# A change to a kernel

A Trainium2 kernel in raw Bass. Each change is traced through the code before it is run; then its result is given, and at the end why.

## The inputs

From the reference program:

~~~python
kernel_name = 'mk_metaformer_d1_conv_nchw128_r2_545e35'
_drawn_inputs = setup_inputs
def setup_inputs(seed: int=0):
    np.random.seed(seed)
    _w = jnp.asarray
    def _rec_inputs():
        import jax
        import jax.numpy as jnp
        _gk = jax.random.key(seed)
        x = -0.000125 + 0.9999 * jax.random.normal(jax.random.fold_in(_gk, 1), (4, 64, 128, 128), jnp.float32)
        return x
    x = _rec_inputs()
    def _L0_conv_setup():
        import jax, jax.numpy as jnp
        import numpy as np
        def _conv1x1(x, W, b):
            return jnp.einsum('oc,bchw->bohw', W, x) + b[None, :, None, None]
        key = jax.random.key(seed)
        ks = jax.random.split(key, 9)
        B, Cin, H, W = (4, 64, 128, 128)
        Ck, Cv = (64, 64)
        s = 0.02
        return {'x': jax.random.normal(ks[0], (B, Cin, H, W), dtype=jnp.float32), 'Wk': jax.random.normal(ks[1], (Ck, Cin), dtype=jnp.float32) * s, 'bk': jax.random.normal(ks[2], (Ck,), dtype=jnp.float32) * s, 'Wq': jax.random.normal(ks[3], (Ck, Cin), dtype=jnp.float32) * s, 'bq': jax.random.normal(ks[4], (Ck,), dtype=jnp.float32) * s, 'Wv': jax.random.normal(ks[5], (Cv, Cin), dtype=jnp.float32) * s, 'bv': jax.random.normal(ks[6], (Cv,), dtype=jnp.float32) * s, 'Wr': jax.random.normal(ks[7], (Cin, Cv), dtype=jnp.float32) * s, 'br': jax.random.normal(ks[8], (Cin,), dtype=jnp.float32) * s, 'head_count': 8}
    _L0_conv_all = _L0_conv_setup()
    _L0_conv_in = {k: v for k, v in _L0_conv_all.items() if k in ('Wk', 'bk', 'Wq', 'bq', 'Wv', 'bv', 'Wr', 'br')}
    del _L0_conv_all
    def _L0_ffn_setup():
        import jax, jax.numpy as jnp
        import numpy as np
        B, N, D, C, E, K = (8, 4096, 64, 64, 8, 2)
        key = jax.random.key(seed)
        k0, k1, k2 = jax.random.split(key, 3)
        x = jax.random.normal(k0, (B, N, D), dtype=jnp.float32)
        router_w = jax.random.normal(k1, (D, E), dtype=jnp.float32) * 0.05
        router_b = jnp.zeros((E,), dtype=jnp.float32)
        expert_w = jax.random.normal(k2, (E, D, C), dtype=jnp.float32) * (1.0 / np.sqrt(D))
        expert_b = jnp.zeros((E, C), dtype=jnp.float32)
        return {'x': x, 'router_w': router_w, 'router_b': router_b, 'expert_w': expert_w, 'expert_b': expert_b}
    _L0_ffn_all = _L0_ffn_setup()
    _L0_ffn_in = {k: v for k, v in _L0_ffn_all.items() if k in ('router_w', 'router_b', 'expert_w', 'expert_b')}
    del _L0_ffn_all
    return {'x': x, 'L0_conv_Wk': _L0_conv_in['Wk'], 'L0_conv_bk': _L0_conv_in['bk'], 'L0_conv_Wq': _L0_conv_in['Wq'], 'L0_conv_bq': _L0_conv_in['bq'], 'L0_conv_Wv': _L0_conv_in['Wv'], 'L0_conv_bv': _L0_conv_in['bv'], 'L0_conv_Wr': _L0_conv_in['Wr'], 'L0_conv_br': _L0_conv_in['br'], 'L0_ffn_router_w': _L0_ffn_in['router_w'], 'L0_ffn_router_b': _L0_ffn_in['router_b'], 'L0_ffn_expert_w': _L0_ffn_in['expert_w'], 'L0_ffn_expert_b': _L0_ffn_in['expert_b']}
def setup_inputs(seed=0):
    import zlib
    import numpy as np
    out = dict(_drawn_inputs(seed))
    spreads = {'L0_ffn_router_b': (0.0, 0.1), 'L0_ffn_expert_b': (0.0, 0.295)}
    factors = {'L0_conv_br': 3.255}
    for name, (base, spread) in spreads.items():
        noise = np.random.default_rng([zlib.crc32(name.encode()), seed]).standard_normal(out[name].shape)
        drawn = base * np.exp(spread * noise) if base else spread * noise
        out[name] = jnp.asarray(drawn.astype(out[name].dtype))
    for name, factor in factors.items():
        out[name] = (out[name] * factor).astype(out[name].dtype)
    return out
~~~

## The kernel

This version passes the check below. Parts that the changes do not touch are left out, as marked.

~~~python
from contextlib import ExitStack
import numpy as np
import concourse.bass as bass
from concourse import mybir
ALU = mybir.AluOpType
ACT = mybir.ActivationFunctionType
AX_X = mybir.AxisListType.X
F32 = mybir.dt.float32
F16 = mybir.dt.float16
BF16 = mybir.dt.bfloat16
P = 128
BATCH, C, HW = 4, 64, 128 * 128
HEADS = 8
E = 8
S = 2
NT = 512
NJ = NT // P
TPB = HW // (S * NT)
TILES = BATCH * TPB
GR = NJ * S
SE = S * E
# ... lines 22 to 26 left out
QUAD = 4
QUADS = TPB // QUAD
QJ, QG = QUAD * NJ, QUAD * GR
PAIRS = E // 2
AHEAD_STEPS = 6
AHEAD = 2
NLG = SE + S
def constants():
    eye = np.eye(P, dtype=np.float32)
    half = np.arange(P) // C
    same = (half[:, None] == half[None, :]).astype(np.float32)
    centre = eye - same / C
# ... lines 39 to 46 left out
    first = np.broadcast_to(np.arange(E, 0, -1, dtype=np.float32), (P, E))
# ... lines 48 to 50 left out
    bias_rows = np.zeros((P, P), np.float32)
    for k in range(2, KIND):
        bias_rows[:SE, k * SE:(k + 1) * SE] = np.eye(SE)
    f32 = np.concatenate([eye, centre, same, heads, parts, first, means, bias_rows, both], axis=1)
# ... lines 55 to 61 left out
    return np.ascontiguousarray(f32), sel.reshape(P, CHUNKS * P), np.eye(P, dtype=np.float16)
def metaformer_block(nc, x, Wk, bk, Wq, bq, Wv, bv, Wr, br, router_w, router_b, expert_w, expert_b,
                     const32, const_sel, const_eye, out):
    x_t = x.rearrange("b c h w -> b c (h w)").rearrange("b c (s i n) -> b s c i n", s=S, n=NT)
    o_t = out.rearrange("b c h w -> b c (h w)").rearrange("b c (s i n) -> b s c i n", s=S, n=NT)
    with ExitStack() as ctx:
# ... lines 68 to 73 left out
        eye, centre, same_half, same_head, part_scale, first_wins, half_mean, bias_rows, add_halves = (
            k32[:, sum(widths[:i]):sum(widths[:i + 1])] for i in range(len(widths)))
        same_head, bias_rows = same_head[0:C, :], bias_rows[0:SE, :]
# ... lines 77 to 79 left out
        w_cen = sb("w_cen", [P, 3, P])
        w_mean = sb("w_mean", [P, 3])
        wk_bd = sb("wk_bd", [P, P])
        wq_bd = sb("wq_bd", [P, P])
# ... lines 84 to 87 left out
        bk_rows = sb("bk_rows", [P, NT // C, C], BF16)
# ... lines 89 to 94 left out
        rw_nat = sb("rw_nat", [P, P])
        rw_bd = sb("rw_bd", [P, P])
        ew_nat = sb("ew_nat", [P, E // 2, C])
        ew = sb("ew", [P, E // 2, C])
        eb_in = sb("eb_in", [SE, P])
        eb_nat = sb("eb_nat", [P, P])
# ... lines 101 to 103 left out
        xin = sb("xin", [P, 2, NT])
        xT = sb("xT", [P, 2, NT])
        sq = sb("sq", [P, 2, NT])
        stat = sb("stat", [P, 7, GR])
        xnT = sb("xnT", [P, 2, NJ, P + 1])
        xn = sb("xn", [P, 2, NT])
        keys = sb("keys", [P, 2, NT])
        kept = sb("kept", [P, TPB * NT])
# ... lines 112 to 117 left out
        x1 = sb("x1", [P, 2, NT])
        sq_half = sb("sq_half", [P, 2, GR, C // 2])
        lg = sb("lg", [P, TPB * NJ, NLG])
        ssq = sb("ssq", [P, TPB, GR])
        bstat = sb("bstat", [P, 5, TPB * GR])
        gstat = sb("gstat", [P, 6, QG])
        gl = sb("gl", [P, QG, E])
# ... lines 125 to 129 left out
        x1d = sb("x1d", [P, 2, S, NT])
        grows = sb("grows", [P, 2, NT], F16)
        gbs = sb("gbs", [P, PAIRS, NT])
        z = sb("z", [P, CHUNKS, NT])
        osb = sb("osb", [P, 2, NT])
        bank = [ctx.enter_context(nc.psum_tensor(f"bank{i}", [P, NT], F32)) for i in range(8)]
        bA, bB, bC, bD, bE, bF, bG, bH = bank
        attn_bank = [bB, bD]
        gb_bank = [[bC, bE], [bF, bG]]
        out_bank = [bH, bA]
# ... lines 140 to 146 left out
        set_pe = sem("set_pe")
# ... lines 148 to 159 left out
        q_ready = sem("q_ready")
# ... lines 161 to 173 left out
        dev_done = sem("dev_done")
# ... lines 175 to 177 left out
        low_done = sem("low_done")
# ... lines 179 to 186 left out
        out_done = sem("out_done")
        stored = [sem(f"stored{i}") for i in range(2)]
        credit = {norm_done: 2, sum_done: 2, q_ready: 2, lg_ready: 2, x1_kept: 2, x1_done: 2, ssq_done: 2, half_summed: 2,
                  out_done: 2, grows_done: 2, xT_squared: 1, xn_copied: 1, k_done: 1, q_done: 1, x1_squared: 1,
                  lg_copied: 1, gT_ready: 1, stored[0]: 16, stored[1]: 16,
                  z_dve: PAIRS, gb_copied: PAIRS, z_pool: PAIRS, prod_done: CHUNKS, gb_ready[0]: 2 * PAIRS, low_done: 2}
        credit = {s.name: n for s, n in credit.items()}
        N_FIN_PE, N_FIN_DVE, N_STAT, N_DEV = 4, 6, 9, 7
# ... lines 195 to 197 left out
        def done(eng, signal, n, more=0):
            eng.wait_ge(signal, n + (more + credit.get(signal.name, 0)))
# ... lines 200 to 206 left out
        def _(sp):
# ... lines 208 to 210 left out
            def spread(i, u):
                for s in range(S):
                    for d in range(2):
                        sp.dma_start(x1d[C * d:C * d + C, u, s, :],
                                     kept[C * s:C * s + C, bass.ds(i * NT, NT)]).then_inc(x1d_in[u], 16)
# ... lines 216 to 223 left out
            for s in range(S):
                rows = slice(C * s, C * s + C)
# ... lines 226 to 228 left out
            for s in range(S):
                rows = slice(C * s, C * s + C)
# ... lines 231 to 237 left out
            def batch(b, has_next):
# ... lines 239 to 258 left out
                with sp.Fori(0, TPB // 2 - 1) as pair:
                    i = 2 * pair
                    for u in range(2):
# ... lines 262 to 265 left out
                        done(sp, out_done, t + 1)
                        store(b, i + u, u)
                for u in range(2):
# ... lines 269 to 271 left out
                    done(sp, out_done, b * TPB + TPB - 1 + u)
# ... lines 273 to 279 left out
            for u in range(2):
                done(sp, stored[u], 16 * S * TILES // 2)
        def over_experts(a):
            return a.unsqueeze(2).to_broadcast([P, QG, E])
        def by_half(a):
# ... lines 285 to 291 stand in the diff
            return g2[:, :, kind, :].unsqueeze(2).to_broadcast([P, QJ, copies, SE])
        @block.gpsimd
        def _(pool):
            for tile in (w_nat, rw_nat, eb_in):
                pool.memset(tile[:], 0.0).then_inc(cleared, 1)
            give_credit(pool, z_pool, half_summed)
            pool.wait_ge(cleared, 3)
            for s in range(S):
                rows = slice(C * s, C * s + C)
                pool.dma_start(w_nat[0:C, 2, rows], Wv).then_inc(weights_by_pool, 16)
                pool.dma_start(rw_nat[rows, E * s:E * s + E], router_w).then_inc(weights_by_pool, 16)
                pool.dma_start(ew_nat[rows, :, :], expert_w.rearrange("(p a) d c -> a d p c", a=2)[s]
                               ).then_inc(weights_by_pool, 16)
                pool.dma_start(eb_in[E * s:E * s + E, rows], expert_b).then_inc(weights_by_pool, 16)
            pool.dma_start(w_nat[0:C, 3, 0:C], Wr).then_inc(weights_by_pool, 16)
            def products(b, i, u):
                t = b * TPB + i + u
                pool.wait_ge(x1d_in[u], b * (32 * TPB) + i * 32 + 64)
                for j in range(PAIRS):
# ... lines 311 to 313 left out
                    pool.tensor_tensor(z[:, c, :], gbs[:, j, :], x1d[:, u, 1, :], ALU.mult).then_inc(z_pool, 1)
# ... lines 315 to 326 left out
        def _(act):
            give_credit(act, x1_kept, grows_done, gb_copied, xT_squared, xn_copied, k_done, q_done, x1_squared, low_done)
            def take_x(t, u):
                act.wait_ge(xT_ready, t + 1)
                done(act, norm_done, t, -1)
                nc.scalar.copy(xT[:, u, :], bD[:, :]).then_inc(xT_copied, 1)
                nc.scalar.activation(sq[:, u, :], bD[:, :], ACT.Square, scale=C ** -0.5).then_inc(xT_squared, 1)
            def root(t):
                act.wait_ge(stat_own, t * N_STAT + 6)
                nc.scalar.activation(stat[:, 6, :], stat[:, 3, :], ACT.Sqrt).then_inc(norm_own, 1)
            def take_xn(t, u):
                act.wait_ge(xn_ready, t + 1)
                done(act, q_ready, t, -1)
                nc.scalar.copy(xn[:, u, :], bB[:, :]).then_inc(xn_copied, 1)
            def batch(b, has_next):
                t0 = b * TPB
                def take_kq(i, u):
                    t = t0 + i + u
                    act.wait_ge(k_ready, t + 1)
# ... lines 346 to 352 stand in the diff
                    for u in range(2):
                        take_x(t0 + i + u + 2, u)
                        take_kq(i, u)
                        root(t0 + i + u + 2)
                        take_xn(t0 + i + u + 1, 1 - u)
# ... lines 358 to 360 left out
                def keep(i, u):
# ... lines 362 to 364 left out
                    nc.scalar.copy(kept[:, bass.ds((i + u) * NT, NT)], x1[:, u, :]).then_inc(x1_kept, 1)
                    act.wait_ge(x1T_ready, t + 1)
                    done(act, half_summed, t, -1)
                    nc.scalar.activation(sq[:, u, :], bA[:, :], ACT.Square, scale=C ** -0.5).then_inc(x1_squared, 1)
                    done(act, lg_ready, t + 1)
# ... lines 370 to 377 stand in the diff
                    n = b * QUADS + q
                    act.wait_ge(gate_dve, n * N_GATE + 9)
                    nc.scalar.activation(gex[:, :, :], gd[:, 0], ACT.Exp).then_inc(exp_done, 1)
                    nc.scalar.activation(gstat[:, 5, :], gstat[:, 2, :], ACT.Exp).then_inc(exp_done, 1)
                def high(q):
                    n = b * QUADS + q
                    act.wait_ge(gate_dve, n * N_GATE + 19)
                    done(act, gT_ready, n * (QUAD // 2))
                    for kind, k0, copies in ((0, 0, 1), (1, 2, 3)):
                        nc.scalar.copy(gT_kinds(k0, copies), gate_copies(kind, copies)).then_inc(high_done, 1)
                def low(q):
                    n = b * QUADS + q
                    act.wait_ge(gate_dve, n * N_GATE + 20)
                    for kind, k0, copies in ((0, 1, 1), (1, 5, 3)):
                        nc.scalar.activation(gT_kinds(k0, copies), gate_copies(kind, copies), ACT.Copy,
                                             scale=1.0 / LO).then_inc(low_done, 1)
                def gate_rows(h, u):
# ... lines 395 to 397 left out
                    nc.scalar.copy(grows[:, u, :], bB[:, u * (NT // 2):(u + 1) * (NT // 2)].bitcast(F16)
                                   ).then_inc(grows_done, 1)
                def copy_gates(t, *js):
                    for j in js:
                        act.wait_ge(gb_ready[1], t * PAIRS + j + 1)
                        done(act, z_pool, t * PAIRS, j + 1 - PAIRS)
                        nc.scalar.copy(gbs[:, j, :], gb_bank[1][j % 2][:, :]).then_inc(gb_copied, 1)
                with act.Fori(0, QUAD // 2) as pair:
                    for u in range(2):
                        keep(2 * pair, u)
# ... lines 408 to 415 stand in the diff
                    if i == TPB - 2:
                        low(0)
# ... lines 418 to 454 stand in the diff
            take_xn(0, 0)
            root(1)
            act.wait_ge(weights_in, 16 * N_LOADS)
            with act.Fori(0, BATCH - 1) as b:
# ... lines 459 to 461 left out
        def _(dve):
            n_set = [0]
            def then(ins, wait=True):
                n_set[0] += 1
                ins.then_inc(set_dve, 1)
                if wait:
                    dve.wait_ge(set_dve, n_set[0])
            def newton(out, root, variance, work):
                return [lambda: dve.scalar_tensor_tensor(work[0], root, -0.5, root, ALU.mult, ALU.mult),
                        lambda: dve.tensor_tensor(work[1], work[0], variance, ALU.mult),
                        lambda: dve.scalar_tensor_tensor(out, work[1], 1.5, root, ALU.add, ALU.mult)]
            def sum_x(t, u):
# ... lines 474 to 478 left out
                dve.scalar_tensor_tensor(stat[:, 1, :], stat[:, 0, :], 1.0 / C ** 2, stat[:, 0, :],
                                         ALU.mult, ALU.mult).then_inc(stat_own, 1)
            def vary_x(t, u):
# ... lines 482 to 491 left out
            def measure_x(t, u):
                sum_x(t, u)
                vary_x(t, u)
            def normalise(t, u):
                own = t * N_STAT
                dve.wait_ge(norm_own, t + 1)
                for k, step in enumerate(newton(stat[:, 5, :], stat[:, 6, :], stat[:, 4, :], (stat[:, 0, :], stat[:, 1, :]))):
                    if k:
                        dve.wait_ge(stat_own, own + 6 + k)
                    step().then_inc(stat_own, 1)
                dve.wait_ge(stat_own, own + N_STAT)
                done(dve, sum_done, t, -1)
                dve.tensor_tensor(xnT[:, u, :, 0:P].rearrange("p j (s c) -> p j s c", s=S),
                                  xT[:, u, :].rearrange("p (j s c) -> p j s c", j=NJ, s=S),
                                  stat[:, 5, :].rearrange("p (j s) -> p j s", s=S).unsqueeze(3)
                                  .to_broadcast([P, NJ, S, C]), ALU.mult).then_inc(norm_done, 1)
            give_credit(dve, norm_done, x1_done, ssq_done, out_done, z_dve, lg_copied)
            then(dve.memset(ones16[:, :], 1.0), False)
            then(dve.memset(zeros16[:, :], 0.0), False)
            then(dve.memset(bk_rows[:, :, :], 0.0), False)
            then(dve.memset(xnT[:, :, :, :], 1.0), False)
            then(dve.memset(att[:, :], 0.0))
            for u in range(2):
                measure_x(u, u)
                normalise(u, u)
            dve.wait_ge(identity_in, 16)
            def less_mean(k, rows, width):
                then(dve.tensor_reduce(w_mean[0:rows, k:k + 1], w_nat[0:rows, k, 0:width], AX_X, ALU.add))
                then(dve.tensor_scalar(w_mean[0:rows, k:k + 1], w_mean[0:rows, k:k + 1], -1.0 / C, None, ALU.mult))
                if k < 2:
                    then(dve.scalar_tensor_tensor(w_cen[:, k, :], same_half, w_mean[:, k:k + 1], w_nat[:, k, :],
                                                  ALU.mult, ALU.add))
                else:
                    then(dve.tensor_scalar(w_cen[0:C, k, :], w_nat[0:C, k, :], w_mean[0:C, k:k + 1], None, ALU.add))
# ... lines 526 to 533 left out
            then(dve.tensor_copy(bk_part[0:1, 0, :], bk_row[0:1, 0, :]))
            then(dve.tensor_tensor(bk_row[0:1, 1, :], bk_row[0:1, 0, :], bk_part[0:1, 0, :], ALU.subtract))
            then(dve.tensor_copy(bk_part[0:1, 1, :], bk_row[0:1, 1, :]))
            then(dve.tensor_tensor(bk_row[0:1, 2, :], bk_row[0:1, 1, :], bk_part[0:1, 1, :], ALU.subtract))
            for k in range(3):
# ... lines 539 to 554 stand in the diff
            then(dve.tensor_tensor(eb_left[:, 1, :], eb_left[:, 0, :], eb_part[:, 1, :], ALU.subtract))
            then(dve.tensor_copy(eb_part[:, 2, :], eb_left[:, 1, :]))
            then(dve.tensor_scalar(eb_left[:, 0, :], eb_part[:, 0, :], part_scale[:, 0:1], None, ALU.mult))
            then(dve.scalar_tensor_tensor(eb_left[:, 1, :], eb_part[:, 1, :], part_scale[:, 1:2],
                                          eb_left[:, 0, :], ALU.mult, ALU.add))
            then(dve.scalar_tensor_tensor(eb_rows[:, :], eb_part[:, 2, :], part_scale[:, 2:3],
                                          eb_left[:, 1, :], ALU.mult, ALU.add))
            assert n_set[0] == N_SET_DVE
            def batch(b, has_next):
                t0 = b * TPB
                with dve.Fori(0, TPB // 2 - 1) as pair:
                    for u in range(2):
                        t = t0 + 2 * pair + u + 2
                        measure_x(t, u)
                        normalise(t, u)
# ... lines 570 to 573 left out
                dve.tensor_tensor(sT_sb[:, :], bF[:, 0:P], same_half, ALU.mult).then_inc(fin_dve, 1)
                dve.wait_ge(fin_pe, pe_f + 2)
                dve.scalar_tensor_tensor(ctx_sb[:, :], bv_row[:, :], s_sb[:, P:P + 1], bG[:, 0:C],
                                         ALU.mult, ALU.add).then_inc(fin_dve, 1)
                dve.wait_ge(fin_pe, pe_f + 3)
                dve.tensor_tensor(ctxT_sb[:, :], bF[0:C, 0:P], same_head, ALU.mult).then_inc(fin_dve, 1)
# ... lines 580 to 588 left out
                    dve.scalar_tensor_tensor(x1[:, u, :], attn_bank[u][:, :], br_col[:, 0:1], xin[:, u, :],
                                             ALU.add, ALU.add).then_inc(x1_done, 1)
                def measure(t, i, u, *between):
                    for step in between:
                        step()
# ... lines 594 to 602 stand in the diff
                        def run():
                            if k[0] == 4:
                                dve.wait_ge(dev_root, n + 1)
                            elif k[0]:
                                dve.wait_ge(dev_done, n * N_DEV + k[0])
                            else:
                                done(dve, ssq_done, t0 + tiles.stop)
                                done(dve, lg_copied, t0 + tiles.stop)
                            k[0] += 1
                            fn().then_inc(dev_done, 1)
                        return run
                    steps = [
                        lambda: dve.tensor_tensor(bstat[:, 0, g].rearrange("p (a s) -> p a s", s=S), mean, mean,
                                                  ALU.mult),
                        lambda: dve.tensor_tensor(bstat[:, 1, g], ssq[:, tiles, :].rearrange("p t g -> p (t g)"),
                                                  bstat[:, 0, g], ALU.subtract),
                        lambda: dve.tensor_scalar(bstat[:, 2, g], bstat[:, 1, g], 0.0, EPS_FFN, ALU.max, ALU.add),
                        lambda: dve.reciprocal(bstat[:, 0, g], bstat[:, 2, g]),
                        *newton(bstat[:, 3, g], bstat[:, 4, g], bstat[:, 2, g], (bstat[:, 1, g], bstat[:, 0, g]))]
                    assert len(steps) == N_DEV
                    return [step(fn) for fn in steps]
                def gate_steps(q, part, issued=0):
                    n = b * QUADS + q
                    own = n * N_GATE
                    first = first_wins.unsqueeze(1).to_broadcast([P, QG, E])
                    kinds = g2[:, :, :, :].rearrange("p a k (s e) -> p a k s e", s=S)
                    over_dev = by_half(over_experts(bstat[:, 3, bass.ds(q * QG, QG)]))
                    k = [issued]
                    def step(fn):
                        def run():
                            if k[0]:
                                dve.wait_ge(gate_dve, own + k[0])
                            k[0] += 1
                            fn().then_inc(gate_dve, 1)
                        return run
                    def choose():
                        dve.wait_ge(exp_done, n * 2 + 2)
                        return dve.tensor_tensor(gl[:, :, :], gex[:, :, :], gk[:, 0], ALU.mult)
                    def left():
                        dve.wait_ge(high_done, n * 2 + 2)
                        return dve.tensor_tensor(g2[:, :, :, :], g2[:, :, :, :],
# ... lines 644 to 650 stand in the diff
                                                 .rearrange("p a (s e) -> p a s e", s=S), over_dev, ALU.mult)
                    def tied(j):
                        return lambda: dve.scalar_tensor_tensor(gk[:, j], gd[:, j], 0.0, first, ALU.is_ge, ALU.mult)
                    def lowest(j):
                        return lambda: dve.tensor_reduce(gstat[:, 1, :], gk[:, j], AX_X, ALU.max)
                    def mask(j):
                        return lambda: dve.tensor_tensor(gk[:, j], gk[:, j], over_experts(gstat[:, 1, :]),
                                                         ALU.is_equal)
                    steps = [
                        scale,
                        lambda: dve.tensor_tensor(gl[:, :, :], gl[:, :, :],
                                                  rb_row[:, :].unsqueeze(1).to_broadcast([P, QG, E]), ALU.add),
                        lambda: dve.tensor_reduce(gstat[:, 0, :], gl[:, :, :], AX_X, ALU.max),
                        lambda: dve.tensor_tensor(gd[:, 0], gl[:, :, :], over_experts(gstat[:, 0, :]), ALU.subtract),
                        tied(0), lowest(0), mask(0),
                        lambda: dve.scalar_tensor_tensor(gd[:, 1], gk[:, 0], -BIG, gd[:, 0], ALU.mult, ALU.add),
                        lambda: dve.tensor_reduce(gstat[:, 2, :], gd[:, 1], AX_X, ALU.max),
                        lambda: dve.tensor_tensor(gd[:, 1], gd[:, 1], over_experts(gstat[:, 2, :]), ALU.subtract),
                        tied(1), lowest(1), mask(1),
                        lambda: dve.tensor_tensor(gk[:, 0], gk[:, 0], gk[:, 1], ALU.add),
                        choose,
                        lambda: dve.tensor_scalar(gstat[:, 3, :], gstat[:, 5, :], 1.0, None, ALU.add),
                        lambda: dve.reciprocal(gstat[:, 4, :], gstat[:, 3, :]),
                        lambda: dve.tensor_tensor(kinds[:, :, 1], by_half(gl[:, :, :]),
                                                  by_half(over_experts(gstat[:, 4, :])), ALU.mult),
                        lambda: dve.tensor_tensor(kinds[:, :, 0], kinds[:, :, 1], over_dev, ALU.mult),
                        left]
                    assert len(steps) == N_GATE
                    return [step(fn) for fn in steps]
                def product(h, u, j, *between):
                    t = t0 + h * 2 + u
                    if j == 0:
                        dve.wait_ge(x1d_in[u], b * (32 * TPB) + h * 64 + 64)
                    c = j * S
                    done(dve, gb_ready[0], t * PAIRS + j + 1)
                    done(dve, prod_done, t * CHUNKS, c + 1 - CHUNKS)
                    dve.tensor_tensor(z[:, c, :], gb_bank[0][j % 2][:, :], x1d[:, u, 0, :],
                                      ALU.mult).then_inc(z_dve, 1)
                    for step in between:
                        step()
                def result(h, u, *between):
# ... lines 692 to 694 left out
                    dve.tensor_tensor(osb[:, u, :], out_bank[u][:, :], kept[:, bass.ds(h * (2 * NT) + u * NT, NT)],
                                      ALU.add).then_inc(out_done, 1)
                    for step in between:
                        step()
                def rest_of_tile(h, u, steps):
                    product(h, u, 2, *steps[0])
                    product(h, u, 3, *steps[1])
                    product(h + u, 1 - u, 0, *steps[2])
                    result(h, u, *steps[3])
                    product(h + u, 1 - u, 1, *steps[4])
                residual(0, 0)
                with dve.Fori(0, QUAD // 2) as pair:
                    i = 2 * pair
# ... lines 708 to 728 stand in the diff
                    g = [now[4:5], now[5:7], now[7:8], now[8:9], now[9:10]]
                    rest_of_tile(2 * q, 1, g)
                    g = [now[10:12], now[12:13], now[13:14], [], []]
                    rest_of_tile(2 * q + 1, 0, g)
# ... lines 733 to 748 stand in the diff
            batch(BATCH - 1, False)
        @block.tensor
        def _(pe):
            def turned(dst, src, identity, step=P):
                for j in range(NJ):
                    ins = pe.transpose(dst[:, j * P:(j + 1) * P], src[:, j * step:j * step + P], identity)
                return ins
            give_credit(pe, sum_done, q_ready, lg_ready, prod_done, gT_ready, gb_ready[0])
            def turn_x(b, h, u):
                pe.wait_ge(x_in[u], b * (32 * TPB) + h * 32 + 32)
                done(pe, xT_squared, b * TPB + h * 2 + u)
                turned(bD, xin[:, u, :], eye).then_inc(xT_ready, 1)
            def turn_back(t, u):
                done(pe, norm_done, t + 1)
                done(pe, xn_copied, t)
                for j in range(NJ):
                    ins = pe.transpose(bB[:, j * P:(j + 1) * P], xnT[:, u, j, 0:P], eye)
                ins.then_inc(xn_ready, 1)
            def batch(b, has_next):
                t0 = b * TPB
                def keys_queries(t, u):
                    done(pe, xn_copied, t + 1)
                    done(pe, k_done, t)
                    pe.matmul(bC[:, :], ones16[:, :], bk_rows[:, :, :].rearrange("p g c -> p (g c)"),
                              start=True, stop=False, skip_group_check=True)
                    for j in range(NJ):
                        ins = pe.matmul(bC[:, j * P:(j + 1) * P], xn[:, u, j * P:(j + 1) * P], wk_bd[:, :],
# ... lines 776 to 789 stand in the diff
                    for u in range(2):
                        t = t0 + i + u
                        turn_x(b, pair + 1, u)
                        keys_queries(t, u)
                        turn_back(t + 1, 1 - u)
# ... lines 795 to 797 left out
                turn_back(t + 1, 1)
# ... lines 799 to 805 left out
                pe.transpose(bF[:, 0:P], s_sb[:, 0:P], eye).then_inc(fin_pe, 1)
# ... lines 807 to 813 left out
                def attend(t, i, u):
                    done(pe, x1_done, t, -1)
                    pe.matmul(attn_bank[u][:, :], att[:, :], kept[:, bass.ds(i * NT, NT)],
                              start=True, stop=True).then_inc(attn_ready, 1)
                def route(t, u):
                    done(pe, x1_done, t + 1)
                    done(pe, x1_squared, t)
                    turned(bA, x1[:, u, :], eye).then_inc(x1T_ready, 1)
                    done(pe, lg_copied, t)
                    for j in range(NJ):
                        ins = pe.matmul(bC[:, j * P:(j + 1) * P], x1[:, u, j * P:(j + 1) * P], rw_bd[:, :],
# ... lines 825 to 830 stand in the diff
                    for u in range(2):
                        attend(t0 + i + u + 1, i + u + 1, 1 - u)
                        route(t0 + i + u, u)
                attend(t0 + TPB - 1, TPB - 1, 1)
                for u in range(2):
                    route(t0 + TPB - 2 + u, u)
                def turn_gates(h, odd):
                    if not odd:
                        done(pe, low_done, b * (2 * QUADS) + h + 2)
                    done(pe, grows_done, t0 + h * 2)
                    for j in range(2 * NJ):
                        ins = pe.transpose(bB[:, j * C:(j + 1) * C].bitcast(F16), gT[:, 2 * NJ * odd + j, :],
                                           eye16[:, :])
                    ins.then_inc(gT_ready, 1)
# ... lines 845 to 850 left out
                def experts(h, u, has_next=True, beside={}):
                    t = t0 + h * 2 + u
                    done(pe, out_done, t, -1)
                    pe.matmul(out_bank[u][:, :], eb_rows[:, :], grows[:, u, :], start=True, stop=False,
                              skip_group_check=True)
                    for j in range(PAIRS):
                        if j in beside:
                            beside[j]()
                        for s in (1, 0):
                            if j + AHEAD < PAIRS:
                                broadcast(t, u, j + AHEAD, s)
                            elif has_next:
                                broadcast(t + 1, 1 - u, j + AHEAD - PAIRS, s)
                        for s in range(S):
                            done(pe, z_done[s], t * PAIRS + j + 1)
                            pe.matmul(out_bank[u][C * s:C * s + C, :], ew[:, j, :], z[:, j * S + s, :], start=False,
                                      stop=(j == PAIRS - 1), skip_group_check=True).then_inc(prod_done, 1)
# ... lines 868 to 870 left out
                turn_gates(0, 0)
                for j in range(AHEAD):
                    for s in (1, 0):
                        broadcast(t0, 0, j, s)
                with pe.Fori(0, QUADS - 1) as q:
                    for odd in range(2):
                        h = 2 * q + odd
# ... lines 878 to 889 stand in the diff
            pe.wait_ge(identity_in, 16)
            for u in range(2):
# ... lines 892 to 907 stand in the diff
            batch(BATCH - 1, False)
_INS = ['x', 'L0_conv_Wk', 'L0_conv_bk', 'L0_conv_Wq', 'L0_conv_bq', 'L0_conv_Wv', 'L0_conv_bv', 'L0_conv_Wr',
        'L0_conv_br', 'L0_ffn_router_w', 'L0_ffn_router_b', 'L0_ffn_expert_w', 'L0_ffn_expert_b']
_OUTS = [((BATCH, C, 128, 128), 'float32')]
def kernel(**inputs):
# ... lines 913 to 930 left out
~~~

## The check

Each version is built for the chip and then run in the instruction-level simulator with its race detector on. The run must end, and the outputs must be finite and agree with the reference within bounds. A version can fail by a data race, a semaphore race, a deadlock, NaN or inf, wrong values, a read of memory that it has not written, or a refusal by the build. The simulator fills memory that was never written with NaN and refuses most reads of bytes that still belong to an earlier tile. The race detector takes semaphore waits and drains, with what follows from them, as order. Queue order serves between TensorE's matmuls and transposes, except in the row-tile case below; on another engine it does not order a compute instruction's write after an earlier compute instruction's read, whatever the distance. It also counts as data races, when nothing orders them, two engines on one PSUM bank and 32-partition quadrant, reads included; two matmuls from different row tiles of one tiling mode into one bank and quadrant; and two Pool instructions in which different Q7 cores both read or both write the same 16 partitions, the cores being counted from each operand's start partition. A wait on an engine's compute instruction covers its earlier compute instructions. Most reads of SBUF or PSUM bytes last written under another tensor's name are refused, padding included.

## Change 1, to the kernel above

~~~diff
--- before.py
+++ after.py
@@ -285,7 +285,10 @@
             return a.rearrange("p (a s) e -> p a s e", s=S)
         def of_channels(a):
             return a.rearrange("p (g c) -> p g c", c=C)
-        part_groups = [slice(0, QUAD * GR), slice(QUAD * GR, TPB * GR)]
+        part_tiles = [slice(0, QUAD), slice(QUAD, 2 * QUAD), slice(2 * QUAD, TPB)]
+        PARTS = len(part_tiles)
+        def part_groups(part):
+            return slice(part_tiles[part].start * GR, part_tiles[part].stop * GR)
         def gT_kinds(k0, copies):
             return gT[:, :, k0 * SE:(k0 + copies) * SE].rearrange("p a (k r) -> p a k r", k=copies)
         def gate_copies(kind, copies):
@@ -346,7 +349,7 @@
                     done(act, sum_done, t, -1)
                     nc.scalar.activation(keys[:, u, :], bC[:, :], ACT.Relu).then_inc(k_done, 1)
                     done(act, q_ready, t + 1)
-                    nc.scalar.activation(kept[:, bass.ds((i + u) * NT, NT)], bA[:, :], ACT.Relu,
+                    nc.scalar.activation(kept[:, bass.ds((i + u) * NT, NT)], bH[:, :], ACT.Relu,
                                          bias=bq_col[:, 0:1]).then_inc(q_done, 1)
                 with act.Fori(0, TPB // 2 - 1) as pair:
                     i = 2 * pair
@@ -370,8 +373,8 @@
                     nc.scalar.copy(lg[:, bass.ds((i + u) * NJ, NJ), :],
                                    bC[:, :].rearrange("p (j n) -> p j n", j=NJ)[:, :, 0:NLG]).then_inc(lg_copied, 1)
                 def dev_roots(part):
-                    g = part_groups[part]
-                    n = 2 * b + part
+                    g = part_groups(part)
+                    n = PARTS * b + part
                     act.wait_ge(dev_done, n * N_DEV + 4)
                     nc.scalar.activation(bstat[:, 4, g], bstat[:, 0, g], ACT.Sqrt).then_inc(dev_root, 1)
                 def exponent(q):
@@ -408,8 +411,11 @@
                 dev_roots(0)
                 for i in range(QUAD, TPB):
                     keep(i - i % 2, i % 2)
-                    if i == QUAD + 5:
+                    if i == 2 * QUAD:
+                        dev_roots(1)
+                    if i == 2 * QUAD + 1:
                         exponent(0)
+                    if i == TPB - 4:
                         nc.scalar.activation(table_out[:, 0:1], bq_col[:, :], ACT.Sqrt, scale=0.0)
                     if i == TPB - 3:
                         high(0)
@@ -418,37 +424,36 @@
                 gate_rows(0, 0)
                 gate_rows(0, 1)
                 copy_gates(t0, 0, 1)
-                dev_roots(1)
+                dev_roots(2)
                 nc.scalar.activation(table_out[:, 1:2], bq_col[:, :], ACT.Exp, scale=0.0)
-                def pair_of_tiles(h, high=lambda: None, low=lambda: None, exponent=lambda: None):
+                def pair_of_tiles(h, first=lambda: None, second=lambda: None, third=lambda: None):
                     t = t0 + h * 2
                     copy_gates(t, 2, 3)
-                    high()
+                    first()
                     copy_gates(t + 1, 0, 1)
-                    low()
+                    second()
                     copy_gates(t + 1, 2)
-                    exponent()
+                    third()
                     gate_rows(h + 1, 0)
                     copy_gates(t + 1, 3)
                     copy_gates(t + 2, 0, 1)
                     gate_rows(h + 1, 1)
                 with act.Fori(0, QUADS - 1) as q:
-                    pair_of_tiles(2 * q, exponent=lambda: exponent(q + 1))
-                    pair_of_tiles(2 * q + 1, high=lambda: high(q + 1), low=lambda: low(q + 1))
-                pair_of_tiles(TPB // 2 - 2)
+                    pair_of_tiles(2 * q, third=lambda: exponent(q + 1))
+                    pair_of_tiles(2 * q + 1, first=lambda: high(q + 1), second=lambda: low(q + 1))
+                h, t, n = TPB // 2 - 2, t0 + TPB - 2, t0 + TPB
                 if not has_next:
-                    copy_gates(t0 + TPB - 2, 2, 3)
-                    copy_gates(t0 + TPB - 1, 0, 1, 2, 3)
+                    pair_of_tiles(h)
+                    copy_gates(t, 2, 3)
+                    copy_gates(t + 1, 0, 1, 2, 3)
                 else:
-                    t, n = t0 + TPB - 2, t0 + TPB
-                    take_x(n, 0)
+                    pair_of_tiles(h, second=lambda: take_x(n, 0), third=lambda: root(n))
+                    take_x(n + 1, 1)
                     copy_gates(t, 2, 3)
-                    root(n)
-                    copy_gates(t + 1, 0, 1)
-                    take_x(n + 1, 1)
-                    copy_gates(t + 1, 2, 3)
                     root(n + 1)
+                    copy_gates(t + 1, 0, 1, 2)
                     take_xn(n, 0)
+                    copy_gates(t + 1, 3)
             take_x(0, 0)
             root(0)
             take_x(1, 1)
@@ -539,16 +544,16 @@
                 then(dve.tensor_copy(bk_rows[32 * k:32 * k + 1, :, :],
                                      bk_row[0:1, k, :].unsqueeze(1).to_broadcast([1, NT // C, C])), False)
             dve.wait_ge(set_pe, 1)
-            then(dve.tensor_copy(wk_bd[:, :], bA[:, 0:P]), False)
-            then(dve.tensor_copy(wq_bd[:, :], bA[:, P:2 * P]))
+            then(dve.tensor_copy(wk_bd[:, :], bH[:, 0:P]), False)
+            then(dve.tensor_copy(wq_bd[:, :], bH[:, P:2 * P]))
             assert n_set[0] == N_SET_KEYS
             dve.wait_ge(set_pe, 2)
             then(dve.tensor_copy(wvT[:, :], bG[:, 0:C]), False)
             then(dve.tensor_copy(wrT[0:C, :], bG[0:C, C:P]), False)
             then(dve.tensor_copy(ew[:, :, :].rearrange("p a c -> p (a c)"), bF[:, 0:E // 2 * C]), False)
-            then(dve.tensor_copy(rw_bd[:, :], bH[:, P:2 * P]))
+            then(dve.tensor_copy(rw_bd[:, :], bA[:, P:2 * P]))
             then(dve.tensor_copy(rw_bd[:, SE:NLG], half_mean))
-            then(dve.tensor_copy(eb_nat[:, :], bH[:, 0:P]))
+            then(dve.tensor_copy(eb_nat[:, :], bA[:, 0:P]))
             then(dve.tensor_copy(eb_part[:, 0, :], eb_nat[:, :]))
             then(dve.tensor_tensor(eb_left[:, 0, :], eb_nat[:, :], eb_part[:, 0, :], ALU.subtract))
             then(dve.tensor_copy(eb_part[:, 1, :], eb_left[:, 0, :]))
@@ -594,9 +599,9 @@
                     done(dve, half_summed, t + 1)
                     dve.tensor_reduce(ssq[:, i + u, :], sq_half[:, u], AX_X, ALU.add).then_inc(ssq_done, 1)
                 def deviations(part):
-                    g = part_groups[part]
-                    tiles = slice(0, QUAD) if part == 0 else slice(QUAD, TPB)
-                    n = 2 * b + part
+                    g = part_groups(part)
+                    tiles = part_tiles[part]
+                    n = PARTS * b + part
                     mean = lg[:, tiles.start * NJ:tiles.stop * NJ, SE:NLG]
                     k = [0]
                     def step(fn):
@@ -644,7 +649,7 @@
                                                  gT[:, :, :].rearrange("p a (k r) -> p a k r", r=SE)[:, :, 0:3:2, :],
                                                  ALU.subtract)
                     def scale():
-                        dve.wait_ge(dev_done, (2 * b + part) * N_DEV + N_DEV)
+                        dve.wait_ge(dev_done, (PARTS * b + part) * N_DEV + N_DEV)
                         done(dve, low_done, n * 2)
                         return dve.tensor_tensor(by_half(gl[:, :, :]),
                                                  lg[:, bass.ds(q * QJ, QJ), 0:SE]
@@ -708,21 +713,21 @@
                     for u in range(2):
                         residual(pair + u, 1 - u)
                         measure(t0 + i + u, i, u)
-                early, late = deviations(0), deviations(1)
-                g = gate_steps(0, 0)
-                for step in early[0:4]:
+                first, second, others = (deviations(part) for part in range(PARTS))
+                g, f = gate_steps(0, 0), gate_steps(1, 1)[0:AHEAD_STEPS]
+                for step in first[0:4]:
                     step()
-                between = [early[4:], g[0:3], g[3:6], *[g[k:k + 2] for k in range(6, 16, 2)], g[16:19], g[19:], [], []]
+                between = [first[4:], g[0:3], g[3:6], g[6:9], second[0:4], second[4:] + g[9:10], g[10:13], g[13:16],
+                           g[16:19], f[0:3], g[19:] + f[3:4], f[4:]]
                 assert len(between) == TPB - QUAD
                 for i in range(QUAD, TPB):
                     if i + 1 < TPB:
                         residual((i + 1) // 2, (i + 1) % 2)
                     measure(t0 + i, i - i % 2, i % 2, *between[i - QUAD])
-                for step in late[0:4]:
+                for step in others[0:4]:
                     step()
-                g = gate_steps(1, 1)
-                product(0, 0, 0, *late[4:])
-                product(0, 0, 1, *g[0:AHEAD_STEPS])
+                product(0, 0, 0)
+                product(0, 0, 1, *others[4:])
                 def quad(q, now, ahead):
                     g = [now[0:1], now[1:2], now[2:3], [], now[3:4]]
                     rest_of_tile(2 * q, 0, g)
@@ -733,16 +738,16 @@
                     g = [ahead[0:1], ahead[1:3], ahead[3:4], ahead[4:5], ahead[5:6]]
                     rest_of_tile(2 * q + 1, 1, g)
                 with dve.Fori(0, QUADS - 2) as q:
-                    quad(q, gate_steps(q + 1, 1, AHEAD_STEPS)[AHEAD_STEPS:], gate_steps(q + 2, 1))
+                    quad(q, gate_steps(q + 1, 1, AHEAD_STEPS)[AHEAD_STEPS:], gate_steps(q + 2, 2))
                 quad(QUADS - 2, gate_steps(QUADS - 1, 1, AHEAD_STEPS)[AHEAD_STEPS:], [])
                 h, n = TPB // 2 - 1, t0 + TPB
                 def next_x(fn, u):
                     return [lambda: fn(n + u, u)] if has_next else []
-                rest_of_tile(h - 1, 0, [[]] * 5)
-                rest_of_tile(h - 1, 1, [[], [], [], [], next_x(sum_x, 0)])
-                rest_of_tile(h, 0, [next_x(vary_x, 0), [], next_x(normalise, 0), [], next_x(sum_x, 1)])
-                product(h, 1, 2, *next_x(vary_x, 1))
-                product(h, 1, 3, *next_x(normalise, 1))
+                rest_of_tile(h - 1, 0, [[], [], [], [], next_x(sum_x, 0)])
+                rest_of_tile(h - 1, 1, [next_x(vary_x, 0), [], next_x(normalise, 0), [], next_x(sum_x, 1)])
+                rest_of_tile(h, 0, [next_x(vary_x, 1), [], next_x(normalise, 1), [], []])
+                product(h, 1, 2)
+                product(h, 1, 3)
                 result(h, 1)
             with dve.Fori(0, BATCH - 1) as b:
                 batch(b, True)
@@ -776,14 +781,14 @@
                                         start=False, stop=(j == NJ - 1), skip_group_check=True)
                     ins.then_inc(k_ready, 1)
                     done(pe, q_done, t)
-                    pe.matmul(bA[:, :], wq_bd[:, :], xn[:, u, :], start=True, stop=True).then_inc(q_ready, 1)
+                    pe.matmul(bH[:, :], wq_bd[:, :], xn[:, u, :], start=True, stop=True).then_inc(q_ready, 1)
                 def sums(t, u, last):
                     done(pe, k_done, t + 1)
                     for j in range(NJ):
                         ins = pe.matmul(bE[:, 0:P + 1], keys[:, u, j * P:(j + 1) * P], xnT[:, u, j, :],
                                         start=False, stop=(last and j == NJ - 1), skip_group_check=True)
                     ins.then_inc(sum_done, 1)
-                done(pe, out_done, t0)
+                done(pe, out_done, t0, -1)
                 pe.matmul(bE[:, 0:P + 1], ones16[:, :], zeros16[:, :], start=True, stop=False, skip_group_check=True)
                 with pe.Fori(0, TPB // 2 - 1) as pair:
                     i = 2 * pair
@@ -825,6 +830,7 @@
                                         start=True, stop=True)
                     ins.then_inc(lg_ready, 1)
                 done(pe, q_done, t0 + TPB)
+                done(pe, out_done, t0)
                 attend(t0, 0, 0)
                 with pe.Fori(0, TPB // 2 - 1) as pair:
                     i = 2 * pair
@@ -878,12 +884,13 @@
                         experts(h, 0)
                         experts(h, 1, beside={1: lambda: turn_gates(h + 1, 1 - odd)})
                 h = TPB // 2 - 1
-                experts(h - 1, 0)
                 if has_next:
-                    experts(h - 1, 1, beside={1: lambda: turn_gates(h, 1), 2: lambda: turn_x(b + 1, 0, 0)})
-                    experts(h, 0, beside={3: lambda: turn_x(b + 1, 0, 1)})
-                    experts(h, 1, False, beside={3: lambda: turn_back(t0 + TPB, 0)})
+                    experts(h - 1, 0, beside={2: lambda: turn_x(b + 1, 0, 0)})
+                    experts(h - 1, 1, beside={1: lambda: turn_gates(h, 1), 3: lambda: turn_x(b + 1, 0, 1)})
+                    experts(h, 0)
+                    experts(h, 1, False, beside={1: lambda: turn_back(t0 + TPB, 0)})
                 else:
+                    experts(h - 1, 0)
                     experts(h - 1, 1, beside={1: lambda: turn_gates(h, 1)})
                     experts(h, 0)
                     experts(h, 1, False)
@@ -892,16 +899,16 @@
                 turn_x(0, 0, u)
             turn_back(0, 0)
             pe.wait_ge(set_dve, N_SET_KQ)
-            pe.transpose(bA[:, 0:P], w_cen[:, 0, :], eye)
-            pe.transpose(bA[:, P:2 * P], w_cen[:, 1, :], eye).then_inc(set_pe, 1)
+            pe.transpose(bH[:, 0:P], w_cen[:, 0, :], eye)
+            pe.transpose(bH[:, P:2 * P], w_cen[:, 1, :], eye).then_inc(set_pe, 1)
             pe.wait_ge(weights_in, 16 * N_LOADS)
             pe.wait_ge(weights_by_pool, 16 * N_POOL_LOADS)
             pe.wait_ge(set_dve, N_SET_V)
             pe.transpose(bG[:, 0:C], w_cen[0:C, 2, :], eye[0:C, 0:C])
             pe.transpose(bG[0:C, C:P], w_nat[0:C, 3, 0:C], eye[0:C, 0:C])
             pe.matmul(bF[:, 0:E // 2 * C], centre, ew_nat[:, :, :].rearrange("p a c -> p (a c)"), start=True, stop=True)
-            pe.matmul(bH[:, 0:P], bias_rows, eb_in[:, :], start=True, stop=True)
-            pe.matmul(bH[:, P:2 * P], centre, rw_nat[:, :], start=True, stop=True).then_inc(set_pe, 1)
+            pe.matmul(bA[:, 0:P], bias_rows, eb_in[:, :], start=True, stop=True)
+            pe.matmul(bA[:, P:2 * P], centre, rw_nat[:, :], start=True, stop=True).then_inc(set_pe, 1)
             pe.wait_ge(set_dve, N_SET_KEYS)
             with pe.Fori(0, BATCH - 1) as b:
                 batch(b, True)
~~~

### Trace

1. Hunks in order.
 - Parts: `part_tiles` becomes tiles 0-3, 4-7, 8-15, so PARTS = 3.
 - The query activation in `take_kq` now reads bH, not bA.
 - `dev_roots` counts with `PARTS * b + part`.
 - The `keep` loop gets `dev_roots(1)` at i = 8, `exponent(0)` at i = 9, and the table preload at i = 12.
 - The act tail reorders `take_x`, `root`, `copy_gates`.
 - DVE setup swaps bA and bH.
 - `deviations` and `scale` count by PARTS.
 - DVE `between` is rebuilt, with `f` (six early steps of quad 1) inside it.
 - The quad loop passes part 2 ahead; the DVE tail runs next-batch steps earlier.
 - PE: q goes into bH, the `out_done` wait before the bE clear is one lower, a new `out_done` wait stands before `attend`, the tail moves `turn_x`/`turn_back`, and the setup banks swap.

2. Constants. TPB = 16384/(2*512) = 16, QUAD = 4, QUADS = 4, GR = 8, NJ = 4. The gate list holds 4+3+3+3+7 = 20 steps, so N_GATE = 20. Part groups are 0:32, 32:64, 64:128 of the 128 columns of `bstat`. The mean slices have 16, 16 and 32 rows by 2. Shapes agree.

3. Do the dev counters line up in batch 0? `second[0:4]` sits at between index 4, i = 8, and raises dev_done from 7 to 11. `dev_roots(1)` waits for 1*7+4 = 11 and is queued after `keep(8)`. `second[4]` at i = 9 waits dev_root 2. Act reaches that root before `keep(9)`, and it depends on DVE work issued before. No cycle here. In batch 1, n = 3, so the counts start at 21 after three parts of 7, which is consistent.

4. Does `exponent(0)` get its input? It waits `gate_dve` 9. g[0:3], g[3:6], g[6:9] stand at i = 5, 6, 7, so the count is 9 before DVE does i = 8. `choose` is g[14], at i = 11, and waits exp_done 2; act issues both exponents at i = 9. That wait is satisfied.

5. Setup banks. PE transposes into bH, DVE copies `wk_bd`, `wq_bd` from bH[:, 0:P] and bH[:, P:2 * P], and PE's `pe.wait_ge(set_dve, N_SET_KEYS)` precedes the first q matmul into bH. The assert `n_set[0] == N_SET_KEYS` right after the second copy fixes that count. For bA, PE writes the bias and router products, DVE reads them after `set_pe` 2, and `route` first writes bA only after `done(pe, x1_done, t + 1)`, whose DVE increments follow the setup copies on a path with waits. Both are ordered.

6. q in bH against the last batch's results. `done(pe, out_done, t0, -1)` waits t0-1+2, so results through tile t0-2 (u = 0, bank bH) are complete before the bE clear and the q matmul. bA, which serves tile t0-1, is guarded by the new `done(pe, out_done, t0)` before `attend` and `route`. Closed by those two lines.

7. Now the order inside `between`, i = 4 to 15: index 8 (i = 12) is g[16:19], index 9 (i = 13) is f[0:3], index 10 (i = 14) is `g[19:] + f[3:4]`, index 11 is f[4:]. Twelve entries, so the length assert holds. But quad 1's first step is issued before quad 0's last one. Does anything in f[0] depend on g[19]?

8. f[0] is `scale` of `gate_steps(1, 1)`, with n = 1 in batch 0. Since k[0] = 0 there is no gate wait, then `dve.wait_ge(dev_done, (PARTS * b + part) * N_DEV + N_DEV)` = 14, already met at i = 9. Next is `done(dve, low_done, n * 2)`. `done` adds the credit: `low_done: 2`, so the wait is for 2 + 2 = 4.

9. Who raises `low_done`? Act's `give_credit` names it; the body of `give_credit` is left out. That it gives the 2 of the table agrees with `scale` for n = 0, which waits 2 before any `low`, and with `turn_gates(0, 0)`, which waits 0 + 2 + 2 = 4. The other increments are the two activations in `low(q)`, one each. So 4 needs both activations of `low(0)`.

10. When does `low(0)` run? On act at `if i == TPB - 2:`, i = 14, after `act.wait_ge(gate_dve, n * N_GATE + 20)` = 20 for n = 0. The increments of `gate_dve` issued before f[0] are g[0] to g[18], that is 19. The twentieth is g[19], `left`, at between index 10, behind f[0] in DVE's program.

11. Might another increment bring `gate_dve` to 20? f[0]'s own increment is attached to the instruction behind the wait it is stuck in, and only gate steps on DVE raise this semaphore. DVE's stream is taken in order, so it cannot pass the `low_done` wait to reach `left`. Act cannot pass its wait for 20 either. `left` itself waits `high_done` 2, from `high(0)` at act i = 13, which needs gate_dve 19 and is met; that does not help.

12. Was this hazard present before? Formerly the first scale of quad 1 was issued at `product(0, 0, 1, ...)`, after g[19:] had run. In `quad`, the ahead steps also follow now[13:14], the last step of the quad before. So only the new `between` inverts the two.

13. Does something earlier fail first? The wait is reached in batch 0 at i = 13. Up to there the parts' columns are disjoint in `bstat`, each step in a list waits for its predecessor, and the f steps before index 9 do not exist. The new operands are PSUM bank reads by act and DVE and fp32 slices of existing tensors, which are legal. Names: `first, second, others` in DVE `batch` do not disturb `gate_steps`, which has its own `first`; `h, t, n` in act's `batch` are local to the functions that reuse them.

14. The rest, briefly. In the quad loop, Fori(0, 2) takes quad 2 and 3 scales with part 2, whose seven steps finish in `others[4:]` beforehand. The sum, vary and normalise steps of the next batch keep their order 0 then 1 on DVE, and act issues `take_x(n, 0)`, `root(n)`, `take_x(n + 1, 1)`, `root(n + 1)` in the same order. None of this is reached.

15. Weighing: the cycle is DVE at `low_done` >= 4, held by act's `low(0)` at `gate_dve` >= 20, held by DVE's `left` queued behind the first wait. It holds on every schedule and comes in the first batch, before any other suspected point. The forecast is a hang.

Verdict before the run: it deadlocks (chance of passing: 3 in 100).

### Result

The version deadlocked.

~~~text
DeadlockException: Deadlock detected!
simulate(): machine quiescent with 8 timeline(s) still parked — deadlock:
  Core 0: ACT waits for DVE, DVE waits for ACT.
  The program has branches, so an instruction said to be still to come may never run.
  Core 0: ACT is stuck at I-1064 (Activation, kernel.py:395): gate_dve (Sem136) is 19 and must be >= 20. DVE I-2278 (TensorTensor, kernel.py:654) adds 1 on each pass of its loop, and DVE is stuck in that loop at I-2471; 119 more instructions would add to it.
  Core 0: DVE is stuck at I-2471 (TensorTensor, kernel.py:654): low_done (Sem139) is 2 and must be >= 4. ACT I-1064 (Activation, kernel.py:395) would add 1, but ACT is stuck at it; 7 more instructions would add to it.
  Core 0: SP is stuck at I-5732 (FusedRegOps, just before kernel.py:210): x1_kept (Sem128) is 17 and must be >= 18. ACT I-867 (TensorCopy, kernel.py:368) adds 1 on each pass of its loop, and ACT is stuck in that loop at I-1064; 27 more instructions would add to it.
  Core 0: PL is stuck at I-631 (EventSemaphore, just before kernel.py:324): x1_squared (Sem130) is 16 and must be >= 17. ACT I-876 (Activation, kernel.py:371) adds 1 on each pass of its loop, and ACT is stuck in that loop at I-1064; 27 more instructions would add to it.
  Core 0: PE is stuck at I-4518 (EventSemaphore, just before kernel.py:759): x1_done (Sem127) is 17 and must be >= 18. DVE I-2151 (TensorScalarPtr, kernel.py:594) adds 1 on each pass of 
~~~

## Trying a fix

Steps 8 to 11 found it. DVE I-2471, the first step of `f`, has `low_done` 2 and needs 4; ACT I-1064, in `low(0)`, has `gate_dve` 19 and needs 20. The missing increment is `g[19:]`, queued behind `f[0:3]`, so `between` must issue it first.

~~~diff
--- before.py
+++ after.py
@@ -719,5 +719,5 @@
                     step()
                 between = [first[4:], g[0:3], g[3:6], g[6:9], second[0:4], second[4:] + g[9:10], g[10:13], g[13:16],
-                           g[16:19], f[0:3], g[19:] + f[3:4], f[4:]]
+                           g[16:19], [], g[19:], f]
                 assert len(between) == TPB - QUAD
                 for i in range(QUAD, TPB):
~~~

`left` now runs at i = 14 after `high(0)`, giving `gate_dve` 20; `low(0)` follows `keep(14)` and brings `low_done` to 4 for `f` at i = 15. The list keeps twelve entries and `f` its six steps, so later counts hold. The hidden risk is the tail of the change: the earlier `turn_x` may meet a load in the left-out SP lines, and left-out final products may use bH. The printed waits there close without a cycle. Chance of passing: 83 in 100.

The patched version passed the check.

The pass confirms that nothing hidden in the tail or the bank swap fails the check; the forecast's two risks there were guesses at left-out lines. No chip ran it. The patch cures the fault without added waits, but `f` loses its spread over three slots. The `low_done` wait could instead stand before `kinds[:, :, 1]`, where g2 is first rewritten, but only with `g[19:]` still issued before `f[0]`, since both lists count on `gate_dve`: an earlier `f[0]` would raise it to the 20 that `low(0)` takes for the end of `left`, and `f[1]` would then wait for 21 in front of `left`.

## Why change 1 failed

The rule comes from the code: an in-order stream cannot pass its own wait, so the step that another engine needs before it can satisfy that wait has to be issued first. Before the change, DVE's program order, with `left` ahead of quad 1's `scale`, kept these waits from closing a cycle. The waits are real semaphores, and the Trainium skill's page "PSUM — Partial Sum Buffer" calls the ScalarE and VectorE queues strict FIFO, so a chip would be expected to hang too.

The trace in hindsight. The forecast of a hang was right, and by the real cause. Steps 7 to 11 decided it, and they hold.

Step 9 rested on the left-out body of `give_credit`; the printed `low_done`, before any `low`, settles that. Step 10's place on ACT, i = 14, is borne out by `x1_kept`: 15 tiles plus the credit of 2. Step 11 looked at the shared counter only for f[0]'s increment: even without the `low_done` wait, f[1] would ask `gate_dve` for 21 while `left` was still missing. Steps 5, 6 and 14 lay in part beyond the first run or rested on left-out lines; the patched version's pass agrees with them.

To carry over. When steps of the next round are pulled ahead in an in-order stream, list for each wait among them which engine raises it and which step that engine waits for in turn, and check that this step is issued earlier; check also that a shared step counter still rises in the order its waits assume.
